# Three attention phases, MLP, gated text-image fusion, rotary attention and gated MLP

A Trainium2 kernel in raw Bass, and a series of changes to it. Each change is traced through the code, then its result is given.

The kernel works on 32 batches in 8 groups of 4: three attention phases, then an MLP, and then rounds that interleave the gated fusion, the rotary attention and the gated MLP of neighbouring groups. Each engine has its own instruction block, and only semaphore counts order the blocks. In the rounds the Tensor engine fills PSUM banks in the sequence given by `STEPS`; a use's place in that sequence is its slot, `ring_bank` maps the slot to a bank, and `p_use` counts the fills. Each filled bank is read by the Scalar engine if its use is in `BY_ACT` and by the Vector engine otherwise, and `a_use` and `d_use` count those reads; the `mg` banks are also read by the Scalar engine's `m_tanh`, which `m_th` counts. The steps in `EARLY` run between the MLP groups and after the last one and use only banks 4 and 7, while many SBUF buffers hold two groups under the index `g % 2`.

## The inputs

The reference program's inputs, by name, type and shape:

~~~text
x: float32 [32, 64, 128]
ctx_1024: float32 [32, 64, 128]
mask_SxS2_ik0: int32 [64, 64]
mask_Bx1x1xS2_if1: int32 [32, 1, 1, 64]
mask_Bx1xSxS2_ff0: float32 [32, 1, 64, 64]
L0_xattn_Wq: float32 [128, 128]
L0_xattn_bq: float32 [128]
L0_xattn_Wk: float32 [128, 128]
L0_xattn_bk: float32 [128]
L0_xattn_Wv: float32 [128, 128]
L0_xattn_bv: float32 [128]
L0_xattn_Wo: float32 [128, 128]
L0_xattn_bo: float32 [128]
L0_xattn_ln_gamma: float32 [128]
L0_xattn_ln_beta: float32 [128]
L1_xattn_self_wq: float32 [128, 128]
L1_xattn_self_bq: float32 [128]
L1_xattn_self_wk: float32 [128, 128]
L1_xattn_self_bk: float32 [128]
L1_xattn_self_wv: float32 [128, 128]
L1_xattn_self_bv: float32 [128]
L1_xattn_self_wo: float32 [128, 128]
L1_xattn_self_bo: float32 [128]
L1_xattn_cross_wq: float32 [128, 128]
L1_xattn_cross_bq: float32 [128]
L1_xattn_cross_wk: float32 [128, 128]
L1_xattn_cross_bk: float32 [128]
L1_xattn_cross_wv: float32 [128, 128]
L1_xattn_cross_bv: float32 [128]
L1_xattn_cross_wo: float32 [128, 128]
L1_xattn_cross_bo: float32 [128]
L1_xattn_ff_w1: float32 [128, 512]
L1_xattn_ff_b1: float32 [512]
L1_xattn_ff_w2: float32 [512, 128]
L1_xattn_ff_b2: float32 [128]
L1_xattn_n1_g: float32 [128]
L1_xattn_n1_b: float32 [128]
L1_xattn_n2_g: float32 [128]
L1_xattn_n2_b: float32 [128]
L1_xattn_n3_g: float32 [128]
L1_xattn_n3_b: float32 [128]
L2_xattn_Wt: float32 [128, 128]
L2_xattn_bt: float32 [128]
L2_xattn_Wv: float32 [128, 128]
L2_xattn_bv: float32 [128]
L2_xattn_Wg: float32 [128, 256]
L2_xattn_bg: float32 [128]
L2_xattn_gamma: float32 [128]
L2_xattn_beta: float32 [128]
L3_xattn_ln1_w: float32 [128]
L3_xattn_ln2_w: float32 [128]
L3_xattn_Wq: float32 [128, 1024]
L3_xattn_Wk: float32 [128, 256]
L3_xattn_Wv: float32 [128, 256]
L3_xattn_Wo: float32 [1024, 128]
L3_xattn_Wgate: float32 [128, 512]
L3_xattn_Wup: float32 [128, 512]
L3_xattn_Wdown: float32 [512, 128]
~~~

## The kernel

This version passes the check below. Parts that the changes do not touch are left out, as marked.

~~~python
from contextlib import ExitStack
import numpy as np
import concourse.bass as bass
from concourse import mybir
F32 = mybir.dt.float32
BF16 = mybir.dt.bfloat16
I32 = mybir.dt.int32
ALU = mybir.AluOpType
ACT = mybir.ActivationFunctionType
AX = mybir.AxisListType
B, S, D = 32, 64, 128
H, DH = 16, 8
GB = 4
GT = GB * S
NG = B // GB
NT = B * S // 128
TG = GT // 128
NPH = 3
NP = H // 2
FF = 512
FT = FF // 128
NKV, HD3 = 4, 64
NQ3 = H // 2
MASKED = -float(2 ** 60)
LN_EPS, RMS_EPS, Q_EPS = 1e-5, 1e-6, 1e-5
SC8 = float(DH) ** -0.5
CV = {n: i for i, n in enumerate(
    ["g0", "b0"] + [f"{k}{p}" for p in range(NPH) for k in ("bq", "bk", "bv")] + [f"b1_{i}" for i in range(FT)]
    + ["bt", "bvis", "bg", "ln1", "ln2"])}
RV = {n: i for i, n in enumerate(["bo0", "bo1", "bo2", "b2", "g1", "be1", "g2", "be2", "g3", "be3", "g4", "be4"])}
C_ID, C_E2, C_E1, C_H2, C_PAIR, C_ROPEQ, C_COS, C_SIN, C_END = 0, 128, 256, 384, 386, 394, 522, 586, 650
NK3 = NKV * HD3
S_BANK, PT_BANK, PV_BANK, A_BANK, B_BANK = (0, 1, 2), (3, 4), 5, 6, 7
S3_BANK, PT3_BANK, RING = (0, 1), 3, (6, 7, 4, 2)
def constants():
# ... lines 36 to 50 left out
    c[:, C_ROPEQ:C_ROPEQ + 2 * S] = np.tile(np.concatenate([cos, sin], 1), (2, 1)) * np.float32(HD3 ** -0.5)
# ... lines 52 to 54 left out
def build(nc, dr, out):
    with ExitStack() as ctx:
        def sb(name, shape, dt=F32):
            return ctx.enter_context(nc.sbuf_tensor(name, shape, dt))
        def sem(name):
            return ctx.enter_context(nc.semaphore(name))
# ... lines 61 to 148 left out
        rs3 = sb("rs3", [128, 2, 4])
        hn = sb("hn", [128, 2, 4, D])
        hn_t = sb("hn_t", [128, 2, 2 * GT])
        kc = sb("kc", [128, TG, NK3])
# ... lines 153 to 159 left out
        hm_t = in_t
        hm = a_tok
        sqm = y[:, 0, :, :]
        ssm = sb("ssm", [128, 2, TG])
        msm = sb("msm", [128, 2, TG])
        rsm = sb("rsm", [128, 2, TG])
        ps = ctx.enter_context(nc.psum_tensor("ps", [128, 8, 512], F32))
        ident = cst[:, C_ID:C_ID + 128]
        A, Bk, PV = ps[:, A_BANK, :], ps[:, B_BANK, :], ps[:, PV_BANK, :]
        def col(name):
            i = CV[name]
            return cv[:, i:i + 1]
        def row(name, n=TG):
            return rv[:, RV[name], :].unsqueeze(1).to_broadcast([128, n, D])
        names = """ld_x0 ld_x ld_small ld_rv ld_w0 ld_wa ld_ctx0 ld_ctx ld_w ld_m ld_w3 cst_bf quant q_sum q_abs q_gam q_gc ones_set vz pz
            ln0_mv ln0_ve ln0_r ln0 m_bias m3_split
            pe_in act_in pe_qk dve_l dve_k dve_r pe_v dve_v pe_s dve_max pe_sm act_exp pe_pt act_pt pe_pv act_ot
            pe_ot dve_rc dve_atok pe_at act_at pe_o pool_res dve_y dve_st dve_mv dve_ve pool_r dve_yn pool_yg pool_x
            f_in f_ine f_h f_g f_o f_y f_st f_mv f_ve f_r f_yn f_yg f_x f_res
            v_sum v_mean v_pe v_evac v_half g_max g_max2 g_exp g_er g_sc g_gp g_sig g_w g_f
            g_st g_mv g_ve g_r g_yn g_yg g_x
            h_sq h_ms h_r h_n p_use d_use a_use d_kr d_q s3 s3m s3x s3e s3s s3r s3n t3 t3e pv3 pv3e
            m_sq m_ms m_r m_n m_th st_out""".split()
        sm = {n: sem(n) for n in names}
        block = ctx.enter_context(nc.Block())
        STEPS = (
            (("l_in", 3), ("md", -3), ("in", 1), ("l_text", 3), ("q0", 1), ("q1", 1)),
            (("k", 1), ("q2", 1), ("q3", 1), ("l_gate", 3), ("q4", 1)),
            (("m_in", -2), ("q5", 1), ("mg0", -2), ("mu0", -2), ("kt", 1), ("q6", 1)),
            (("q7", 1), ("mg1", -2), ("mu1", -2), ("v", 1), ("out", -1), ("l_back", 3)),
        )
        ROUNDS = range(-3, NG + 3)
        EARLY = {3: ((-3, 0),), 4: ((-3, 1),), 5: ((-3, 2), (-3, 3)), 6: ((-2, 0), (-2, 1)), 7: ((-2, 2),), 8: ((-2, 3),)}
        NEARLY = 8
        BY_ACT = ("in", "l_in", "l_text", "l_gate", "l_back", "kt", "v", "m_in")
        def step(r, u):
            return [(what, r + d) for what, d in STEPS[u] if 0 <= r + d < NG]
        order = [use for r in ROUNDS for u in range(GB) for use in step(r, u)]
        slot = {use: n for n, use in enumerate(order)}
        def filled(what, g):
            return slot[what, g] + 1
        def ring_bank(n):
            return (4, 7)[n % 2] if n < NEARLY else RING[n % len(RING)]
        def before(n):
            return max((m for m in range(n) if ring_bank(m) == ring_bank(n)), default=None)
        def bank_of(what, g):
            return ps[:, ring_bank(slot[what, g]), :]
        def released(what, g):
            mine = what in BY_ACT
            return (sm["a_use" if mine else "d_use"],
                    sum((w in BY_ACT) == mine for w, _ in order[:slot[what, g] + 1]))
        NW = NPH * NG
        NS = NPH * B
        def v_slot(u, c, h2):
            return (u % 2) * 16 + (u // 2) * 8 + 2 * c + h2
        @block.sync
        def _(eng):
            x_v = dr["x_tok"].rearrange("(n p) d -> p n d", p=128)
            wa_v = wa[:, :, :, :].rearrange("p a b c -> p (a b c)")
            eng.dma_start(wa_v[:, 0:4 * 128], dr["wa"][:, 0:4 * 128]).then_inc(sm["ld_w0"], 16)
            eng.dma_start(x_all[:, 0:TG, :], x_v[:, 0:TG, :]).then_inc(sm["ld_x0"], 16)
            eng.dma_start(ctx_t[:, 0:GT], dr["ctx_t"][:, 0:GT]).then_inc(sm["ld_ctx0"], 16)
            eng.dma_start(x_all[:, TG:NT, :], x_v[:, TG:NT, :]).then_inc(sm["ld_x"], 16)
            eng.dma_start(ctx_t[:, GT:], dr["ctx_t"][:, GT:]).then_inc(sm["ld_ctx"], 16)
            eng.dma_start(wa_v[:, 4 * 128:], dr["wa"][:, 4 * 128:]).then_inc(sm["ld_wa"], 16)
# ... lines 225 to 231 left out
            for half in range(2):
                eng.dma_start(m3[half * S:(half + 1) * S, :, :], m3_src).then_inc(sm["ld_w3"], 16)
            eng.dma_start(ctx_tok[:, :, :], dr["ctx_tok"].rearrange("(n p) d -> p n d", p=128)).then_inc(sm["ld_w3"], 16)
            for t, n in ((wq3[:, :, :].rearrange("p a b -> p (a b)"), "wq3"),
                         (wk3[:, :], "wk3"),
# ... lines 237 to 241 left out
            for g in range(NG):
                eng.wait_ge(*released("md", g))
                eng.dma_start(o_v[:, TG * g:TG * g + TG, :], x_all[:, TG * g:TG * g + TG, :])\
                   .then_inc(sm["st_out"], 16)
# ... lines 246 to 248 left out
        def _(pe):
# ... lines 250 to 269 left out
            def kv_src(w):
                ph, g = divmod(w, NG)
                return in_t[:, w % 2, :] if ph == 1 else ctx_t[:, g * GT:g * GT + GT]
# ... lines 273 to 284 left out
            def project_v(w):
                ph = w // NG
                pe.wait_ge(sm["dve_k"], w + 1)
                for t in range(TG):
                    ins = mm(A[:, t * 128:t * 128 + 128], kv_src(w)[:, t * 128:t * 128 + 128], wa[:, ph, 2, :],
                             start=True, stop=True)
                ins.then_inc(sm["pe_v"], 1)
# ... lines 292 to 313 left out
            def subtract_max(t):
                pe.wait_ge(sm["dve_max"], t + 1)
                mm(ps[:, S_BANK[t % 3], :], idb[:, 0, :], negm[:, t % 4, :].unsqueeze(2).to_broadcast([128, NP, S]),
                   start=False, stop=True, skip_group_check=True).then_inc(sm["pe_sm"], 1)
            def transpose_probs(t):
                pe.wait_ge(sm["act_exp"], t + 1)
                if t >= 2:
                    pe.wait_ge(sm["act_pt"], t - 1)
                for c in range(4):
                    ins = nc.tensor.transpose(ps[:, PT_BANK[t % 2], c * 128:c * 128 + 128],
                                              probs[:, t % 2, c * 128:c * 128 + 128], ident)
                ins.then_inc(sm["pe_pt"], 1)
# ... lines 326 to 349 left out
            def out_features(w):
                pe.wait_ge(sm["dve_atok"], w + 1)
                for t in range(TG):
                    ins = nc.tensor.transpose(Bk[:, t * 128:t * 128 + 128], a_tok[:, w % 2, t, :], ident)
                ins.then_inc(sm["pe_at"], 1)
            def project_out(w):
                pe.wait_ge(sm["act_at"], w + 1)
                for t in range(TG):
                    ins = mm(Bk[:, t * 128:t * 128 + 128], a_t[:, w % 2, t * 128:t * 128 + 128], wa[:, w // NG, 3, :],
                             start=True, stop=True)
                ins.then_inc(sm["pe_o"], 1)
# ... lines 361 to 387 left out
            def mlp_in(g):
                pe.wait_ge(sm["pool_x"], NG + g + 1)
                for t in range(TG):
                    ins = nc.tensor.transpose(ps[:, PT_BANK[0], t * 128:t * 128 + 128], x_all[:, TG * g + t, :], ident)
                ins.then_inc(sm["f_in"], 1)
# ... lines 393 to 411 left out
            def part_in(what, g):
                if what == "in":
                    pe.wait_ge(sm["h_n"], g + 1)
                    src = [hn[:, g % 2, i, :] for i in range(4)]
                elif what == "m_in":
                    pe.wait_ge(sm["m_n"], g + 1)
                    src = [hm[:, g % 2, i, :] for i in range(TG)]
                elif what == "kt":
# ... lines 420 to 431 left out
            def part_q(g, i):
                if i == 0:
                    pe.wait_ge(*released("in", g))
                for j in range(2):
                    ins = mm(bank_of(f"q{i}", g)[:, j * GT:j * GT + GT], wq3[:, 2 * i + j, :], hn_t[:, g % 2, 0:GT],
                             start=True, stop=True, skip_group_check=True)
                return ins
            def part_kv(what, g):
                for i in range(TG):
                    ins = mm(bank_of(what, g)[:, i * NK3:i * NK3 + NK3], hn_t[:, g % 2, GT + i * 128:GT + i * 128 + 128],
                             (wk3 if what == "k" else wv3)[:, :], start=True, stop=True, skip_group_check=True)
                return ins
            def part_out(g):
                pe.wait_ge(sm["pv3e"], GB * (g + 1))
                for t in range(TG):
                    for i in range(8):
                        ins = mm(bank_of("out", g)[:, t * 128:t * 128 + 128], a3_t[:, g % 2, i, t * 128:t * 128 + 128],
                                 wo3[:, i, :], start=(i == 0), stop=(i == 7), skip_group_check=True)
                return ins
            def part_text(g):
                pe.wait_ge(*released("l_in", g))
                return mm(bank_of("l_text", g)[:, 0:GT], wl2[:, 0, :], xl_t[:, g % 2, :], start=True, stop=True)
            def part_gate(g):
                pe.wait_ge(*released("l_text", g))
                bank = bank_of("l_gate", g)
                for b in range(GB):
                    n = g * GB + b
                    mm(bank[:, GT + b * S:GT + b * S + S], vp[:, n:n + 1].to_broadcast([128, 128]),
                       tp_t[:, g % 2, b * S:b * S + S], start=True, stop=True, skip_group_check=True)
                return mm(bank[:, 0:GT], wl2[:, 2, :], tp_t[:, g % 2, :], start=True, stop=True, skip_group_check=True)
            def part_gate_up(g, j, i):
                if (j, i) == (0, 0):
                    pe.wait_ge(*released("m_in", g))
                for c in range(2):
                    f = 2 * i + c
                    ins = mm(bank_of(("mg", "mu")[j] + str(i), g)[:, c * GT:c * GT + GT], wg3[:, j, f * 128:f * 128 + 128],
                             hm_t[:, g % 2, :], start=True, stop=True, skip_group_check=True)
                return ins
            def part_down(g):
                pe.wait_ge(*released("mu1", g))
                for t in range(TG):
                    for i in range(FT):
                        ins = mm(bank_of("md", g)[:, t * 128:t * 128 + 128], h3[:, i, t * 128:t * 128 + 128], wd3[:, i, :],
                                 start=(i == 0), stop=(i == FT - 1), skip_group_check=True)
                return ins
            def fill(what, g):
# ... lines 478 to 498 left out
                else:
                    ins = part_gate_up(g, "gu".index(what[1]), int(what[2]))
                ins.then_inc(sm["p_use"], 1)
            def scores3(t):
                g, u = divmod(t, GB)
                gs = g % 2
                bank = ps[:, S3_BANK[t % 2], :]
                if u == 0:
                    pe.wait_ge(sm["d_q"], NQ3 * (g + 1))
                    pe.wait_ge(*released("kt", g))
                if t >= 2:
                    pe.wait_ge(sm["s3x"], t - 1)
# ... lines 511 to 514 left out
                for a in range(2):
                    for m in range(4):
                        h, c = (m % 2) * S, (2 * a + m // 2) * 128
                        ins = mm(bank[h:h + S, c:c + 128], q3[:, gs, u, 4 * a + m, :],
                                 k3[:, gs, u, 2 * a:2 * a + 2, :], start=False, stop=True, skip_group_check=True)
                ins.then_inc(sm["s3"], 1)
            def transpose3(t):
                pe.wait_ge(sm["s3n"], t + 1)
                if t >= 1:
                    pe.wait_ge(sm["t3e"], t)
                for c in range(4):
                    ins = nc.tensor.transpose(ps[:, PT3_BANK, c * 128:c * 128 + 128],
                                              probs[:, t % 2, c * 128:c * 128 + 128], ident)
                ins.then_inc(sm["t3"], 1)
# ... lines 529 to 576 left out
        def _(act):
            A_ = nc.scalar.activation
# ... lines 579 to 582 left out
            act.wait_ge(sm["ld_small"], 32)
            A_(idb[:, :, :].rearrange("p a b -> p (a b)"), cst[:, 0:384], ACT.Copy).then_inc(sm["cst_bf"], 1)
            def evac_in(w):
                ph = w // NG
                act.wait_ge(sm["pe_in"], w + 1)
                if ph == 0:
                    ins = A_(in_t[:, w % 2, :], A[:, 0:GT], ACT.Identity, bias=col("b0"), scale=col("g0"))
                else:
                    ins = A_(in_t[:, w % 2, :], A[:, 0:GT], ACT.Copy)
                ins.then_inc(sm["act_in"], 1)
            def exps(t):
                act.wait_ge(sm["pe_sm"], t + 1)
                A_(probs[:, t % 2, :], ps[:, S_BANK[t % 3], :], ACT.Exp, scale=SC8).then_inc(sm["act_exp"], 1)
            def evac_pt(t):
                act.wait_ge(sm["pe_pt"], t + 1)
                A_(probs_t[:, t % 2, :], ps[:, PT_BANK[t % 2], :], ACT.Copy).then_inc(sm["act_pt"], 1)
            def evac_ot(t):
                w, u = divmod(t, GB)
                act.wait_ge(sm["pe_pv"], t + 1)
                c = (u % 2) * S
                A_(o_t[:, w % 2, u // 2, :, c:c + S], PV[:, u * 128:u * 128 + 128].rearrange("p (h q) -> p h q", h=2),
                   ACT.Copy).then_inc(sm["act_ot"], 1)
            def evac_at(w):
                act.wait_ge(sm["pe_at"], w + 1)
                A_(a_t[:, w % 2, :], Bk[:, 0:GT], ACT.Identity, bias=col(f"bv{w // NG}")).then_inc(sm["act_at"], 1)
            evac_in(0)
            for t in range(NS + 8):
# ... lines 610 to 621 left out
            def f_in(g):
                act.wait_ge(sm["f_in"], g + 1)
                A_(in_t[:, g % 2, :], ps[:, PT_BANK[0], 0:GT], ACT.Copy).then_inc(sm["f_ine"], 1)
            def l2_exp(g):
                gs = g % 2
                act.wait_ge(sm["g_max2"], g + 1)
                act.wait_ge(*released("l_gate", g))
                if g >= 2:
                    act.wait_ge(sm["g_f"], g - 1)
                for b in range(GB):
                    ins = A_(ex[:, gs, b, :], agp[:, gs, GT + b * S:GT + b * S + S], ACT.Exp, bias=agm2[:, gs, b:b + 1],
                             scale=2.0, accum_out=exs[:, gs, b:b + 1])
                ins.then_inc(sm["g_exp"], 1)
            def l2_tanh(g):
                act.wait_ge(sm["g_gp"], g + 1)
                if g >= 2:
                    act.wait_ge(sm["g_w"], g - 1)
                A_(gate[:, g % 2, :], gp[:, g % 2, :], ACT.Tanh, bias=bgh[:, :], scale=0.5).then_inc(sm["g_sig"], 1)
            def sq3(g):
                if g >= 2:
                    act.wait_ge(sm["h_n"], g - 1)
                act.wait_ge(sm["g_x"], g + 1)
                for i in range(4):
                    src = x_all[:, TG * g + i, :] if i < 2 else ctx_tok[:, TG * g + i - 2, :]
                    n = 4 * g + i
                    if n >= 2:
                        act.wait_ge(sm["h_sq"], n - 1)
                    A_(sq[:, i % 2, :], src, ACT.Square, accum_out=ss3[:, g % 2, i:i + 1]).then_inc(sm["h_sq"], 1)
            def m_sq(g):
                act.wait_ge(*released("out", g))
                if g >= 2:
                    act.wait_ge(sm["m_n"], g - 1)
                for i in range(TG):
                    n = TG * g + i
                    if n >= 2:
                        act.wait_ge(sm["m_sq"], n - 1)
                    A_(sqm[:, i % 2, :], x_all[:, n, :], ACT.Square, accum_out=ssm[:, g % 2, i:i + 1]).then_inc(sm["m_sq"], 1)
            def read(what, g):
                bank = bank_of(what, g)
                gs = g % 2
                act.wait_ge(sm["p_use"], filled(what, g))
                if what == "in":
                    ins = A_(hn_t[:, gs, :], bank, ACT.Copy, scale=col("ln1"))
                elif what == "m_in":
                    ins = A_(hm_t[:, gs, :], bank[:, 0:GT], ACT.Copy, scale=col("ln2"))
                elif what == "l_in":
                    if g >= 2:
                        act.wait_ge(sm["g_f"], g - 1)
                    ins = A_(xl_t[:, gs, :], bank[:, 0:GT], ACT.Copy)
                elif what == "l_text":
                    ins = A_(tp_t[:, gs, :], bank[:, 0:GT], ACT.Identity, bias=col("bt"))
                elif what == "l_gate":
                    if g >= 2:
                        act.wait_ge(sm["g_gp"], g - 1)
                    ins = A_(agp[:, gs, :], bank, ACT.Copy)
                elif what == "l_back":
                    if g >= 2:
                        act.wait_ge(sm["g_yn"], g - 1)
                    ins = A_(fused[:, gs, :], bank[:, 0:GT], ACT.Copy)
                elif what == "kt":
                    for j in range(2):
                        ins = A_(k3[j * S:j * S + S, gs, :, j::2, :].rearrange("p b a k -> p a b k"),
                                 bank[j * S:j * S + S, :].rearrange("p (a b k) -> p a b k", b=GB, k=S), ACT.Copy)
                else:
                    src = bank.rearrange("p (t a j d) -> p j t a d", t=TG, a=2, j=2)
                    dst = v3[:, gs, :, :, :].rearrange("p (t i) a (j d) -> p i j t a d", i=2, j=2)
                    for j in range(2):
                        for i in range(2):
                            ins = A_(dst[j * S:j * S + S, i, j], src[i * S:i * S + S, j], ACT.Copy)
                ins.then_inc(sm["a_use"], 1)
            def m_tanh(g, i):
                act.wait_ge(sm["p_use"], filled(f"mg{i}", g))
                A_(th[i], bank_of(f"mg{i}", g), ACT.Tanh, scale=0.5).then_inc(sm["m_th"], 1)
            def exps3(t):
                act.wait_ge(sm["s3x"], t + 1)
                A_(p3[:, t % 3, :], p3[:, t % 3, :], ACT.Exp).then_inc(sm["s3e"], 1)
            def evac_t3(t):
                act.wait_ge(sm["t3"], t + 1)
                A_(probs_t[:, t % 2, :], ps[:, PT3_BANK, :], ACT.Copy).then_inc(sm["t3e"], 1)
            def evac_pv3(t):
                g, u = divmod(t, GB)
                act.wait_ge(sm["pv3"], t + 1)
                if g >= 2 and u == 0:
                    act.wait_ge(sm["p_use"], filled("out", g - 2))
                A_(a3_t[:, g % 2, :, u * S:u * S + S], PV.rearrange("p (a q) -> p a q", q=S), ACT.Copy)\
                    .then_inc(sm["pv3e"], 1)
            def batch_step(r, u):
                t = GB * r + u
                uses = step(r, u)
                if 0 <= t < B:
                    exps3(t)
                if u == 0 and 0 <= r - 2 < NG:
                    m_sq(r - 2)
                if u == 2 and 0 <= r + 3 < NG:
                    l2_exp(r + 3)
                if u == 3 and 0 <= r + 3 < NG:
                    l2_tanh(r + 3)
                for n in range(6):
                    if n < len(uses):
                        what, g = uses[n]
                        if what in ("mg0", "mg1"):
                            m_tanh(g, int(what[2]))
                        elif what in BY_ACT:
                            read(what, g)
                    if n == 1 and 0 <= t - 2 < B:
                        evac_t3(t - 2)
                    if n == 3 and 0 <= t - 3 < B:
                        evac_pv3(t - 3)
                if u == 2 and 0 <= r + 2 < NG:
                    sq3(r + 2)
            act.wait_ge(sm["v_sum"], 1)
            A_(vmean[:, :], vpool[:, :], ACT.Copy, scale=1.0 / S).then_inc(sm["v_mean"], 1)
            act.wait_ge(sm["v_pe"], 1)
            A_(vp[:, :], ps[:, 0, 0:B], ACT.Identity, bias=col("bvis")).then_inc(sm["v_evac"], 1)
            act.wait_ge(sm["v_pe"], 2)
            A_(gv[:, :], ps[:, 1, 0:B], ACT.Copy).then_inc(sm["v_evac"], 1)
            f_in(0)
            for g in range(NG):
                if g >= 2:
                    act.wait_ge(sm["f_o"], g - 1)
                for i in range(FT):
                    bank = ((0, 1), (2, 5))[g % 2][i // 2]
                    if i % 2 == 0:
                        act.wait_ge(sm["f_h"], 2 * g + i // 2 + 1)
                    ins = A_(h_t[:, g % 2, i, :], ps[:, bank, (i % 2) * GT:(i % 2) * GT + GT], ACT.Gelu, bias=col(f"b1_{i}"))
                    if i % 2:
                        ins.then_inc(sm["f_g"], 1)
                if g + 1 < NG:
                    f_in(g + 1)
                for early in EARLY.get(g, ()):
                    batch_step(*early)
            for early in EARLY[NG]:
                batch_step(*early)
            act.wait_ge(sm["vz"], 1)
# ... lines 756 to 759 left out
        def _(dve):
            V = nc.vector
# ... lines 762 to 765 left out
            n = 0
            for args in ((qg[:, 0, :], PV[:, 0:4], 1.0 / (D * D), None, ALU.mult),
                         (qg[:, 1, :], qg[:, 0, :], Q_EPS, None, ALU.add),
                         (qg[:, 2, :], qg[:, 1, :], 0.5, None, ALU.mult),
                         (qg[:, 3, :], qg[:, 1, :], -0.5, None, ALU.mult)):
# ... lines 771 to 786 left out
            def ln0(g):
                dve.wait_ge(sm["ld_x" if g else "ld_x0"], 16)
                if g >= 2:
                    dve.wait_ge(sm["ln0"], g - 1)
                for t in range(TG):
                    V.bn_stats(st[:, g % 2, t, :], x_all[:, TG * g + t, :]).then_inc(sm["ln0_mv"], 1)
                for t in range(TG):
                    dve.wait_ge(sm["ln0_mv"], 4 * g + 1 + t)
                    V.bn_aggr(mv[:, g % 2, t, :], st[:, g % 2, t, :]).then_inc(sm["ln0_mv"], 1)
                dve.wait_ge(sm["ln0_mv"], 4 * g + 4)
                V.tensor_scalar(veps[:, g % 2, :], mv[:, g % 2, :, 1], LN_EPS, None, ALU.add).then_inc(sm["ln0_ve"], 1)
            def ln0_norm(g):
                dve.wait_ge(sm["ln0_r"], g + 1)
                for t in range(TG):
                    ins = V.tensor_scalar(xn_all[:, TG * g + t, :], x_all[:, TG * g + t, :], mv[:, g % 2, t, 0:1],
                                          rstd[:, g % 2, t:t + 1], ALU.subtract, ALU.mult)
                ins.then_inc(sm["ln0"], 1)
            def masks():
                dve.wait_ge(sm["ld_m"], 48)
                V.tensor_scalar(bself[:, :], mself[:, :], 0.0, MASKED, ALU.is_equal, ALU.mult)
                V.tensor_scalar(bcross[:, :], mcross[:, :], 0.0, MASKED, ALU.is_equal, ALU.mult).then_inc(sm["m_bias"], 1)
            def evac_qk(w):
                ph, ws = w // NG, w % 2
                dve.wait_ge(sm["pe_qk"], w + 1)
                for j in range(2):
                    V.tensor_scalar(l_op[:, ws, :, j, :], A[:, 0:GT].rearrange("p (b q) -> p b q", q=S), col(f"bq{ph}"),
                                    cst[:, C_H2 + j:C_H2 + j + 1], ALU.add, ALU.mult)
                V.tensor_scalar(k_t[:, ws, :], A[:, GT:2 * GT], col(f"bk{ph}"), None, ALU.add).then_inc(sm["dve_k"], 1)
                dve.wait_ge(sm["dve_k"], w + 1)
                for p in range(NP):
# ... lines 817 to 832 left out
            def smax(t):
                dve.wait_ge(sm["pe_s"], t + 1)
                if t >= 4:
                    dve.wait_ge(sm["pe_sm"], t - 3)
                V.tensor_reduce(negm[:, t % 4, :], ps[:, S_BANK[t % 3], :].rearrange("p (a k) -> p a k", k=S), AX.X,
                                ALU.max, negate=True).then_inc(sm["dve_max"], 1)
            def norm_tok(w):
# ... lines 840 to 846 left out
                V.tensor_tensor(a_tok[:, ws, :, :].rearrange("p t (m j d) -> p (t m) j d", j=2, d=DH),
                                b4[:, :, 0:16].rearrange("p m (j d) -> p m j d", d=DH),
                                rden[:, ws, :, :].unsqueeze(3).to_broadcast([128, 16, 2, DH]), ALU.mult)\
                    .then_inc(sm["dve_atok"], 1)
            def layer_norm(src, n, s, gs, st=st, mv=mv, veps=veps):
                for t in range(TG):
                    V.bn_stats(st[:, gs, t, :], src(t)).then_inc(sm[s + "st"], 1)
                for t in range(TG):
                    dve.wait_ge(sm[s + "st"], TG * n + t + 1)
                    V.bn_aggr(mv[:, gs, t, :], st[:, gs, t, :]).then_inc(sm[s + "mv"], 1)
                dve.wait_ge(sm[s + "mv"], TG * n + TG)
                V.tensor_scalar(veps[:, gs, :], mv[:, gs, :, 1], LN_EPS, None, ALU.add).then_inc(sm[s + "ve"], 1)
            def residual(w):
                ph, g = divmod(w, NG)
# ... lines 861 to 868 left out
                n = w - NG
                V.tensor_tensor(y[:, ws, :, :], src, resb[:, ws, :, :], ALU.add).then_inc(sm["dve_y"], 1)
                dve.wait_ge(sm["dve_y"], w + 1)
                layer_norm(lambda t: y[:, ws, t, :], n, "dve_", ws)
# ... lines 873 to 933 left out
            NL = 2 * NG
            def l2_max(g):
                gs = g % 2
                dve.wait_ge(*released("l_gate", g))
                V.tensor_reduce(agm[:, gs, :], agp[:, gs, GT:2 * GT].rearrange("p (b k) -> p b k", k=S), AX.X, ALU.max)\
                    .then_inc(sm["g_max"], 1)
                dve.wait_ge(sm["g_max"], g + 1)
                V.tensor_scalar(agm2[:, gs, :], agm[:, gs, :], -2.0, None, ALU.mult).then_inc(sm["g_max2"], 1)
            def l2_gate(g):
                gs = g % 2
                dve.wait_ge(sm["g_exp"], g + 1)
                V.reciprocal(exr[:, gs, :], exs[:, gs, :]).then_inc(sm["g_er"], 1)
                dve.wait_ge(sm["g_er"], g + 1)
                V.tensor_tensor(gvr[:, gs, :], exr[:, gs, :], gv[:, g * GB:g * GB + GB], ALU.mult)
                V.tensor_tensor(vpr[:, gs, :], exr[:, gs, :], vph[:, g * GB:g * GB + GB], ALU.mult).then_inc(sm["g_sc"], 1)
                dve.wait_ge(sm["g_sc"], g + 1)
                if g >= 2:
                    dve.wait_ge(sm["g_sig"], g - 1)
                for b in range(GB):
                    ins = V.scalar_tensor_tensor(gp[:, gs, b * S:b * S + S], ex[:, gs, b, :], gvr[:, gs, b:b + 1],
                                                 agp[:, gs, b * S:b * S + S], ALU.mult, ALU.add)
                ins.then_inc(sm["g_gp"], 1)
            def l2_fuse(g):
                gs = g % 2
                dve.wait_ge(sm["g_sig"], g + 1)
                V.scalar_tensor_tensor(wvis[:, gs, :], gate[:, gs, :], 1.0, ex[:, gs, :, :].rearrange("p b k -> p (b k)"),
                                       ALU.add, ALU.mult).then_inc(sm["g_w"], 1)
                dve.wait_ge(sm["g_w"], g + 1)
                if g >= 2:
                    dve.wait_ge(sm["p_use"], filled("l_back", g - 2))
                for b in range(GB):
                    ins = V.scalar_tensor_tensor(fus[:, gs, b * S:b * S + S], wvis[:, gs, b * S:b * S + S],
                                                 vpr[:, gs, b:b + 1], xl_t[:, gs, b * S:b * S + S], ALU.mult, ALU.add)
                ins.then_inc(sm["g_f"], 1)
            def l2_stats(g):
                dve.wait_ge(*released("l_back", g))
                layer_norm(lambda t: fused[:, g % 2, t * 128:t * 128 + 128], g, "g_", g % 2, st2, mv2, veps2)
            def l2_norm(g):
                gs = g % 2
                dve.wait_ge(sm["g_r"], g + 1)
                if g >= 2:
                    dve.wait_ge(sm["g_x"], g - 1)
                for t in range(TG):
                    ins = V.tensor_scalar(yn2[:, gs, t, :], fused[:, gs, t * 128:t * 128 + 128], mv2[:, gs, t, 0:1],
                                          rstd2[:, gs, t:t + 1], ALU.subtract, ALU.mult)
                ins.then_inc(sm["g_yn"], 1)
            def rms_mean(g):
                dve.wait_ge(sm["h_sq"], 4 * g + 4)
                V.tensor_scalar(ms3[:, g % 2, :], ss3[:, g % 2, :], 1.0 / D, RMS_EPS, ALU.mult, ALU.add)\
                    .then_inc(sm["h_ms"], 1)
            def rms(g):
                gs = g % 2
                dve.wait_ge(sm["h_r"], g + 1)
                if g >= 2:
                    dve.wait_ge(sm["p_use"], filled("in", g - 2))
                for i in range(4):
                    src = x_all[:, TG * g + i, :] if i < 2 else ctx_tok[:, TG * g + i - 2, :]
                    ins = V.tensor_scalar(hn[:, gs, i, :], src, rs3[:, gs, i:i + 1], None, ALU.mult)
                ins.then_inc(sm["h_n"], 1)
            def m_rms_mean(g):
                dve.wait_ge(sm["m_sq"], TG * g + TG)
                V.tensor_scalar(msm[:, g % 2, :], ssm[:, g % 2, :], 1.0 / D, RMS_EPS, ALU.mult, ALU.add)\
                    .then_inc(sm["m_ms"], 1)
            def m_rms(g):
                dve.wait_ge(sm["m_r"], g + 1)
                if g >= 2:
                    dve.wait_ge(sm["p_use"], filled("m_in", g - 2))
                for i in range(TG):
                    ins = V.tensor_scalar(hm[:, g % 2, i, :], x_all[:, TG * g + i, :], rsm[:, g % 2, i:i + 1], None, ALU.mult)
                ins.then_inc(sm["m_n"], 1)
            def read_q(g, i):
                if g >= 2 and i == 0:
                    dve.wait_ge(sm["s3"], GB * (g - 1))
                tab = cst[:, C_ROPEQ:C_ROPEQ + 2 * S].rearrange("p (c q) -> p c q", c=2).unsqueeze(2)\
                    .to_broadcast([128, 2, GB, S])
                return V.tensor_tensor(qc[:, i % 2, :, :, :], bank_of(f"q{i}", g).rearrange("p (c b q) -> p c b q", c=2, b=GB),
                                       tab, ALU.mult)
            def sum_q(g, i):
                dve.wait_ge(*released(f"q{i}", g))
                V.tensor_tensor(q3[:, g % 2, :, i, :], qc[:, i % 2, 0, :, :], qc[:, i % 2, 1, :, :], ALU.add)\
                    .then_inc(sm["d_q"], 1)
            def read_k(g):
                half = HD3 // 2
                k = bank_of("k", g).rearrange("p (n d) -> p n d", d=HD3)
                kcv = kc[:, :, :].rearrange("p t (n d) -> p (t n) d", d=HD3)
                ksv = ks[:, :, :].rearrange("p t (n d) -> p (t n) d", d=HD3)
                n = TG * NKV
                V.tensor_tensor(kcv, k, cst[:, C_COS:C_COS + HD3].unsqueeze(1).to_broadcast([128, n, HD3]), ALU.mult)
# ... lines 1022 to 1026 left out
            def sum_k(g):
                dve.wait_ge(*released("k", g))
                V.tensor_tensor(kc[:, :, :], kc[:, :, :], ks[:, :, :], ALU.add).then_inc(sm["d_kr"], 1)
            def read_x(what, g):
                xs = x_all[:, TG * g:TG * g + TG, :]
                return V.tensor_tensor(xs, bank_of(what, g)[:, 0:GT].rearrange("p (t d) -> p t d", d=D), xs, ALU.add)
            def read_gate(g, i):
                dve.wait_ge(sm["m_th"], 2 * g + i + 1)
                return V.scalar_tensor_tensor(th[i], th[i], 1.0, bank_of(f"mg{i}", g), ALU.add, ALU.mult)
            def read_up(g, i):
                dve.wait_ge(*released(f"mg{i}", g))
                return V.scalar_tensor_tensor(h3[:, 2 * i:2 * i + 2, :].rearrange("p n q -> p (n q)"), th[i], 0.5,
                                              bank_of(f"mu{i}", g), ALU.mult, ALU.mult)
            def read(what, g):
                dve.wait_ge(sm["p_use"], filled(what, g))
                if what[0] == "q":
                    ins = read_q(g, int(what[1]))
                elif what == "k":
                    ins = read_k(g)
                elif what in ("out", "md"):
                    ins = read_x(what, g)
                elif what[1] == "g":
                    ins = read_gate(g, int(what[2]))
                else:
                    ins = read_up(g, int(what[2]))
                ins.then_inc(sm["d_use"], 1)
                if what == "k":
                    sum_k(g)
                elif what[0] == "q":
                    sum_q(g, int(what[1]))
            def smax3(t):
                bank = ps[:, S3_BANK[t % 2], :].rearrange("p (a k) -> p a k", k=S)
                dve.wait_ge(sm["s3"], t + 1)
                if t >= 3:
                    dve.wait_ge(sm["s3n"], t - 2)
                V.tensor_reduce(mx3[:, t % 3, :], bank, AX.X, ALU.max).then_inc(sm["s3m"], 1)
                dve.wait_ge(sm["s3m"], t + 1)
                V.tensor_tensor(p3[:, t % 3, :].rearrange("p (a k) -> p a k", k=S), bank,
                                mx3[:, t % 3, :].unsqueeze(2).to_broadcast([128, NP, S]), ALU.subtract)\
                    .then_inc(sm["s3x"], 1)
            def sum3(t):
                dve.wait_ge(sm["s3e"], t + 1)
                V.tensor_reduce(sm3[:, t % 3, :], p3[:, t % 3, :].rearrange("p (a k) -> p a k", k=S), AX.X, ALU.add)\
                    .then_inc(sm["s3s"], 1)
                dve.wait_ge(sm["s3s"], t + 1)
                V.reciprocal(rc3[:, t % 3, :], sm3[:, t % 3, :]).then_inc(sm["s3r"], 1)
            def batch_step(r, u):
                t = GB * r + u
                uses = step(r, u)
                if 0 <= t < B:
                    smax3(t)
                if u == 1 and 0 <= r + 2 < NG:
                    l2_norm(r + 2)
                for n in range(6):
                    if n < len(uses) and uses[n][0] not in BY_ACT:
                        read(*uses[n])
                    if n == 2 and 0 <= t - 1 < B:
                        sum3(t - 1)
                    if n == 3 and u == 1 and 0 <= r - 2 < NG:
                        m_rms(r - 2)
                    if n == 3 and u == 3 and 0 <= r + 3 < NG:
                        l2_fuse(r + 3)
                if u == 0 and 0 <= r + 2 < NG:
                    l2_stats(r + 2)
                if u == 0 and 0 <= r - 2 < NG:
                    m_rms_mean(r - 2)
                if u == 1 and 0 <= r + 3 < NG:
                    l2_max(r + 3)
                if u == 2 and 0 <= r + 3 < NG:
                    l2_gate(r + 3)
                if u == 2 and 0 <= r + 2 < NG:
                    rms_mean(r + 2)
                if u == 3 and 0 <= r + 2 < NG:
                    rms(r + 2)
            dve.wait_ge(sm["v_evac"], 2)
            V.tensor_scalar(vph[:, :], vp[:, :], 0.5, None, ALU.mult)
            V.tensor_scalar(bgh[:, :], col("bg"), 0.5, None, ALU.mult).then_inc(sm["v_half"], 1)
            dve.wait_ge(sm["v_half"], 1)
            for g in range(NG):
                gs = g % 2
                dve.wait_ge(sm["f_o"], g + 1)
                dve.wait_ge(sm["f_res"], g + 1)
                V.tensor_tensor(y[:, gs, :, :], ps[:, A_BANK, 0:GT].rearrange("p (t d) -> p t d", d=D),
                                resb[:, gs, :, :], ALU.add).then_inc(sm["f_y"], 1)
                dve.wait_ge(sm["f_y"], g + 1)
                layer_norm(lambda t: y[:, gs, t, :], g, "f_", gs)
                dve.wait_ge(sm["f_r"], g + 1)
                if g >= 2:
                    dve.wait_ge(sm["f_yg"], g - 1)
                else:
                    dve.wait_ge(sm["pool_yg"], NL - 1 + g)
                for t in range(TG):
                    ins = V.tensor_scalar(yn[:, gs, t, :], y[:, gs, t, :], mv[:, gs, t, 0:1], rstd[:, gs, t:t + 1],
                                          ALU.subtract, ALU.mult)
                ins.then_inc(sm["f_yn"], 1)
                for early in EARLY.get(g + 1, ()):
                    batch_step(*early)
            for r in ROUNDS[2:]:
# ... lines 1125 to 1127 left out
        def _(pool):
            P = nc.gpsimd
            def rsqrt(dst, src, n, done):
                P.tensor_tensor(dst, src, neghalf[:, 0:n], ALU.pow).then_inc(done, 1)
            P.memset(neghalf[:, :], -0.5).then_inc(sm["pz"], 1)
            P.memset(v_bd[:, :, :, :], 0.0).then_inc(sm["pz"], 1)
# ... lines 1134 to 1137 left out
            def ln0_r(g):
                pool.wait_ge(sm["ln0_ve"], g + 1)
                rsqrt(rstd[:, g % 2, :], veps[:, g % 2, :], TG, sm["ln0_r"])
# ... lines 1141 to 1153 left out
            def affine(ve, r, done_yn, yg_s, x_s, n, g, gs, gamma, beta):
                pool.wait_ge(ve, n + 1)
                rsqrt(rstd[:, gs, :], veps[:, gs, :], TG, r)
                scale_shift(done_yn, yg_s, x_s, n, g, gs, gamma, beta, yn, yg)
            def scale_shift(done_yn, yg_s, x_s, n, g, gs, gamma, beta, yn, yg):
                pool.wait_ge(done_yn, n + 1)
                P.tensor_tensor(yg[:, gs, :, :], yn[:, gs, :, :], row(gamma), ALU.mult).then_inc(yg_s, 1)
                pool.wait_ge(yg_s, n + 1)
                P.tensor_tensor(x_all[:, TG * g:TG * g + TG, :], yg[:, gs, :, :], row(beta), ALU.add).then_inc(x_s, 1)
            ln0_r(0)
            ln0_r(1)
# ... lines 1165 to 1217 left out
_OUT = (B, S, D)
def kernel(**inputs):
    import concourse.bacc as bacc
    from concourse.bass_utils import run_bass_kernel_spmd as run
    def i(name):
        return np.asarray(inputs[name])
    def heads(a):
        return a.reshape(4, 2, 2, DH, -1).transpose(2, 0, 1, 3, 4).reshape(128, -1)
    def swap(a):
        return a.reshape(D, -1, 2, HD3 // 2)[:, :, ::-1].reshape(D, -1)
    def pairs(a):
        return a.reshape(D, 2, 2, 4, HD3).transpose(0, 1, 3, 2, 4).reshape(D, NQ3, 2 * HD3)
    def p_first(a, t):
        return a.reshape(t, 128, -1).transpose(1, 0, 2).reshape(128, -1)
# ... lines 1232 to 1259 left out
    dram = {n: nc.dram_tensor("in_" + n, a.shape, mybir.dt.from_np(a.dtype), kind="ExternalInput").ap()
            for n, a in arrays.items()}
    out = nc.dram_tensor("result", (B * S, D), F32, kind="ExternalOutput").ap()
# ... lines 1263 to 1266 left out
~~~

## The check

Each version is built for the chip and then run in the instruction-level simulator with its race detector on. The run must end, and the outputs must be finite and agree with the reference within bounds. A version can fail by a data race (a PSUM bank conflict among them), a semaphore race, a deadlock, NaN or inf, wrong values, a read of memory that it has not written, or a refusal by the build. The simulator fills memory that was never written with NaN and refuses most reads of bytes that still belong to an earlier tile.

## Change 1, to the kernel above

~~~diff
--- before.py
+++ after.py
@@ -183,14 +183,14 @@
         sm = {n: sem(n) for n in names}
         block = ctx.enter_context(nc.Block())
         STEPS = (
-            (("l_in", 3), ("md", -3), ("in", 1), ("l_text", 3), ("q0", 1), ("q1", 1)),
-            (("k", 1), ("q2", 1), ("q3", 1), ("l_gate", 3), ("q4", 1)),
-            (("m_in", -2), ("q5", 1), ("mg0", -2), ("mu0", -2), ("kt", 1), ("q6", 1)),
-            (("q7", 1), ("mg1", -2), ("mu1", -2), ("v", 1), ("out", -1), ("l_back", 3)),
+            (("l_in", 3), ("md", -3), ("in", 1), ("l_text", 3), ("q0", 1), ("l_back", 2), ("q1", 1)),
+            (("k", 1), ("q2", 1), ("q3", 1), ("l_gate", 3), ("q4", 1), ("m_in", -2)),
+            (("mg0", -2), ("mu0", -2), ("q5", 1), ("kt", 1), ("q6", 1)),
+            (("q7", 1), ("mg1", -2), ("mu1", -2), ("v", 1), ("out", -1)),
         )
         ROUNDS = range(-3, NG + 3)
-        EARLY = {3: ((-3, 0),), 4: ((-3, 1),), 5: ((-3, 2), (-3, 3)), 6: ((-2, 0), (-2, 1)), 7: ((-2, 2),), 8: ((-2, 3),)}
-        NEARLY = 8
+        EARLY = {2: ((-3, 0),), 3: ((-3, 1),), 4: ((-3, 2),), 5: ((-3, 3),), 6: ((-2, 0),), 7: ((-2, 1),), 8: ((-2, 2), (-2, 3))}
+        NEARLY = 7
         BY_ACT = ("in", "l_in", "l_text", "l_gate", "l_back", "kt", "v", "m_in")
         def step(r, u):
             return [(what, r + d) for what, d in STEPS[u] if 0 <= r + d < NG]
@@ -656,6 +656,22 @@
                     if n >= 2:
                         act.wait_ge(sm["m_sq"], n - 1)
                     A_(sqm[:, i % 2, :], x_all[:, n, :], ACT.Square, accum_out=ssm[:, g % 2, i:i + 1]).then_inc(sm["m_sq"], 1)
+            def rms(g):
+                gs = g % 2
+                act.wait_ge(sm["h_r"], g + 1)
+                if g >= 2:
+                    act.wait_ge(sm["p_use"], filled("in", g - 2))
+                for i in range(4):
+                    src = x_all[:, TG * g + i, :] if i < 2 else ctx_tok[:, TG * g + i - 2, :]
+                    ins = A_(hn[:, gs, i, :], src, ACT.Copy, scale=rs3[:, gs, i:i + 1])
+                ins.then_inc(sm["h_n"], 1)
+            def m_rms(g):
+                act.wait_ge(sm["m_r"], g + 1)
+                if g >= 2:
+                    act.wait_ge(sm["p_use"], filled("m_in", g - 2))
+                for i in range(TG):
+                    ins = A_(hm[:, g % 2, i, :], x_all[:, TG * g + i, :], ACT.Copy, scale=rsm[:, g % 2, i:i + 1])
+                ins.then_inc(sm["m_n"], 1)
             def read(what, g):
                 bank = bank_of(what, g)
                 gs = g % 2
@@ -712,23 +728,27 @@
                     exps3(t)
                 if u == 0 and 0 <= r - 2 < NG:
                     m_sq(r - 2)
-                if u == 2 and 0 <= r + 3 < NG:
-                    l2_exp(r + 3)
-                if u == 3 and 0 <= r + 3 < NG:
-                    l2_tanh(r + 3)
-                for n in range(6):
+                for n in range(7):
+                    if ("m_in", r - 2) in uses and n == min(2, uses.index(("m_in", r - 2))):
+                        m_rms(r - 2)
                     if n < len(uses):
                         what, g = uses[n]
                         if what in ("mg0", "mg1"):
                             m_tanh(g, int(what[2]))
                         elif what in BY_ACT:
                             read(what, g)
+                    if n == 0 and u == 2 and 0 <= r + 3 < NG:
+                        l2_exp(r + 3)
+                    if n == 1 and u == 3 and 0 <= r + 3 < NG:
+                        l2_tanh(r + 3)
                     if n == 1 and 0 <= t - 2 < B:
                         evac_t3(t - 2)
                     if n == 3 and 0 <= t - 3 < B:
                         evac_pv3(t - 3)
                 if u == 2 and 0 <= r + 2 < NG:
                     sq3(r + 2)
+                if u == 3 and 0 <= r + 2 < NG:
+                    rms(r + 2)
             act.wait_ge(sm["v_sum"], 1)
             A_(vmean[:, :], vpool[:, :], ACT.Copy, scale=1.0 / S).then_inc(sm["v_mean"], 1)
             act.wait_ge(sm["v_pe"], 1)
@@ -981,26 +1001,10 @@
                 dve.wait_ge(sm["h_sq"], 4 * g + 4)
                 V.tensor_scalar(ms3[:, g % 2, :], ss3[:, g % 2, :], 1.0 / D, RMS_EPS, ALU.mult, ALU.add)\
                     .then_inc(sm["h_ms"], 1)
-            def rms(g):
-                gs = g % 2
-                dve.wait_ge(sm["h_r"], g + 1)
-                if g >= 2:
-                    dve.wait_ge(sm["p_use"], filled("in", g - 2))
-                for i in range(4):
-                    src = x_all[:, TG * g + i, :] if i < 2 else ctx_tok[:, TG * g + i - 2, :]
-                    ins = V.tensor_scalar(hn[:, gs, i, :], src, rs3[:, gs, i:i + 1], None, ALU.mult)
-                ins.then_inc(sm["h_n"], 1)
             def m_rms_mean(g):
                 dve.wait_ge(sm["m_sq"], TG * g + TG)
                 V.tensor_scalar(msm[:, g % 2, :], ssm[:, g % 2, :], 1.0 / D, RMS_EPS, ALU.mult, ALU.add)\
                     .then_inc(sm["m_ms"], 1)
-            def m_rms(g):
-                dve.wait_ge(sm["m_r"], g + 1)
-                if g >= 2:
-                    dve.wait_ge(sm["p_use"], filled("m_in", g - 2))
-                for i in range(TG):
-                    ins = V.tensor_scalar(hm[:, g % 2, i, :], x_all[:, TG * g + i, :], rsm[:, g % 2, i:i + 1], None, ALU.mult)
-                ins.then_inc(sm["m_n"], 1)
             def read_q(g, i):
                 if g >= 2 and i == 0:
                     dve.wait_ge(sm["s3"], GB * (g - 1))
@@ -1077,13 +1081,11 @@
                     smax3(t)
                 if u == 1 and 0 <= r + 2 < NG:
                     l2_norm(r + 2)
-                for n in range(6):
+                for n in range(7):
                     if n < len(uses) and uses[n][0] not in BY_ACT:
                         read(*uses[n])
                     if n == 2 and 0 <= t - 1 < B:
                         sum3(t - 1)
-                    if n == 3 and u == 1 and 0 <= r - 2 < NG:
-                        m_rms(r - 2)
                     if n == 3 and u == 3 and 0 <= r + 3 < NG:
                         l2_fuse(r + 3)
                 if u == 0 and 0 <= r + 2 < NG:
@@ -1096,8 +1098,6 @@
                     l2_gate(r + 3)
                 if u == 2 and 0 <= r + 2 < NG:
                     rms_mean(r + 2)
-                if u == 3 and 0 <= r + 2 < NG:
-                    rms(r + 2)
             dve.wait_ge(sm["v_evac"], 2)
             V.tensor_scalar(vph[:, :], vp[:, :], 0.5, None, ALU.mult)
             V.tensor_scalar(bgh[:, :], col("bg"), 0.5, None, ALU.mult).then_inc(sm["v_half"], 1)
~~~

The change moves `rms` and `m_rms` from the Vector to the Scalar engine, reorders `STEPS`, shifts `EARLY` and `NEARLY`, and places `l2_exp` and `l2_tanh` inside the use loop. Two things are to be checked: whether every ring use issued during `EARLY` has a slot below `NEARLY`, and whether every wait around the moved `l_back`, `rms` and `m_rms` is met by work that no engine has queued behind it.

`EARLY` issues steps (-3, 0) to (-2, 3). Under the filter `0 <= r + d < NG`, round -3 keeps `l_in`, `l_text` and `l_gate` of group 0. Round -2 keeps `l_in` and `l_text` of group 1, `l_back` of group 0 and `l_gate` of group 1. These seven uses hold slots 0 to 6, all below `NEARLY = 7`, so they stay in banks 4 and 7. Slot 7, `l_in` of group 2, belongs to round -1.

`l2_fuse(g)` runs in step (g-3, 3), ahead of `l_back` in (g-2, 0). The chain then goes forward: `l2_stats` in (g-2, 0), `l2_norm` in (g-2, 1), `sq3` and `rms_mean` in (g-2, 2), `rms` in (g-2, 3), `in` in (g-1, 0). `m_sq` and `m_rms_mean` stand in (g+2, 0), and `m_rms` in (g+2, 1) at index `min(2, ...)`, never behind `m_in`.

`filled("in", g - 2)` and `filled("m_in", g - 2)` name fills from one round and two rounds earlier, in steps (g-3, 0) and (g, 1), which protects `hn` and `hm`. Both loops run `range(7)`, so `q1` at index 6 is read. `m_rms` waits for work of earlier steps, `rms` for the `h_r` that Pool raises first in the same step, behind the `rms_mean` of the step before, and `l2_exp` and `l2_tanh` still follow the `l2_max` and `l2_gate` of the step before. `l2_stats`, `rms_mean` and `m_rms_mean` wait for work of their own step, but stand behind the use loop.

Verdict: it passes the check.

Result: the version passed the check.

## Change 2, to the kernel above

~~~diff
--- before.py
+++ after.py
@@ -723,6 +723,10 @@
                             m_tanh(g, int(what[2]))
                         elif what in BY_ACT:
                             read(what, g)
+                    if n == 0 and u == 2 and 0 <= r + 3 < NG:
+                        l2_exp(r + 3)
+                    if n == 1 and u == 3 and 0 <= r + 3 < NG:
+                        l2_tanh(r + 3)
                     if n == 1 and 0 <= t - 2 < B:
                         evac_t3(t - 2)
                     if n == 3 and 0 <= t - 3 < B:
~~~

The change adds calls of `l2_exp` and `l2_tanh` inside the use loop of the Scalar engine's `batch_step`, with the calls ahead of that loop kept. Two things are to be checked: whether the counts of `g_exp` and `g_sig` that `l2_gate` and `l2_fuse` wait for stand for that group's own results, and whether `ex`, `exs` and `gate` stay unwritten while the Vector engine reads them.

`l2_exp` ends with `ins.then_inc(sm["g_exp"], 1)`, and a step with `u == 2` now calls it ahead of the loop and again at `n == 0`. Group 0 alone brings `g_exp` to 2, the count that `l2_gate(1)` waits for. `l2_tanh` doubles `g_sig` for `l2_fuse(1)` in the same way. From group 1 on, neither count stands for the group's own results.

Group 0 is handled in step (-3, 2). The shifts there are -2 and 1, so its use list is empty and the second call follows the first directly. Each call writes `ex[:, 0, b, :]` for b = 0 to 3. The second call waits for `g_max2` at 1 and `released("l_gate", 0)`, which is `a_use` at 3; the first call has already waited for both, and neither counts an Exp.

The Trainium skill's "ScalarE: Activation LUTs" page states that back-to-back ACTIVATEs overlap, so issue order gives no completion. The repeated write of `ex` is a data race, met in round -3 before group 1's count matters. Its values are equal; the doubled count is what could let a later group's results be read too early.

Verdict: it fails with a data race.

Result: the version failed with a data race.

~~~text
RaceCondition: Single-core race (core 0)
WRITE(ex) without proper synchronization with prior op WRITE(ex) which is Activation instruction #378, but this WRITE is only synchronized with Activation instructions through #372.
Prior Instruction I-5097 : ACT Activation wait:S[a_use]>=3 out=[dt.float32@ex_set:[[512, 128], [1, 64]], dt.float32@exs_set:[[8, 128], [1, 1]]] in=[dt.float32@o_t_set+256:[[1024, 128], [1, 64]], dt.float32@agm2_set:[[8, 128], [1, 1]], 2, 0] func=ActivationFunctionType.Exp 
Current Instruction I-5103 : ACT Activation wait:S[a_use]>=3 out=[dt.float32@ex_set:[[512, 128], [1, 64]], dt.float32@exs_set:[[8, 128], [1, 1]]] in=[dt.float32@o_t_set+256:[[1024, 128], [1, 64]], dt.float32@agm2_set:[[8, 128], [1, 1]], 2, 0] func=ActivationFunctionType.Exp 
~~~

## Change 3, on top of change 1

~~~diff
--- before.py
+++ after.py
@@ -728,9 +728,11 @@
                     exps3(t)
                 if u == 0 and 0 <= r - 2 < NG:
                     m_sq(r - 2)
-                for n in range(7):
-                    if ("m_in", r - 2) in uses and n == min(2, uses.index(("m_in", r - 2))):
-                        m_rms(r - 2)
+                if u == 2 and 0 <= r + 3 < NG:
+                    l2_exp(r + 3)
+                if u == 3 and 0 <= r + 3 < NG:
+                    l2_tanh(r + 3)
+                for n in range(6):
                     if n < len(uses):
                         what, g = uses[n]
                         if what in ("mg0", "mg1"):
~~~

The change puts calls of `l2_exp` and `l2_tanh` ahead of the use loop in the Scalar engine's `batch_step`, shortens that loop to six, and removes its call of `m_rms`. Two things are to be checked: whether `m_n` reaches the count that `part_in` waits for in every group, and whether `g_exp` and `g_sig` each rise exactly once per group.

`part_in` holds `m_in` with `pe.wait_ge(sm["m_n"], g + 1)`. In the version it starts from, the Scalar engine's `batch_step` calls `m_rms` once per group in rounds 2 to 9, and each call raises `m_n` by one. The diff removes that call, so the wait for `m_in` of group 0 in step (2, 1) loses its increment. Shortening the loop costs the Scalar engine nothing: index 6 is `q1`, which is not in `BY_ACT`.

`l2_exp` is now called ahead of the loop for `u == 2`, while the loop still calls it at `n == 0`. In step (-3, 2) the shifts -2 and 1 leave no uses, so `l2_exp(0)` runs twice in succession. Both calls write `ex[:, 0, b, :]` for b = 0 to 3. The second waits for `g_max2` at 1 and `a_use` at 3, the count after `l_in`, `l_text` and `l_gate` of group 0; the first call has already waited for both.

No wait covers the first call's Exp instructions, so the second write of `ex` is a data race. It comes in round -3, five rounds before the missing `m_n`. `g_exp` and `g_sig` also rise twice per group.

Verdict: it fails with a data race.

Result: the version failed with a data race.

~~~text
RaceCondition: Single-core race (core 0)
WRITE(ex) without proper synchronization with prior op WRITE(ex) which is Activation instruction #373, but this WRITE is only synchronized with Activation instructions through #367.
Prior Instruction I-5088 : ACT Activation wait:S[a_use]>=3 out=[dt.float32@ex_set:[[512, 128], [1, 64]], dt.float32@exs_set:[[8, 128], [1, 1]]] in=[dt.float32@o_t_set+256:[[1024, 128], [1, 64]], dt.float32@agm2_set:[[8, 128], [1, 1]], 2, 0] func=ActivationFunctionType.Exp 
Current Instruction I-5094 : ACT Activation wait:S[a_use]>=3 out=[dt.float32@ex_set:[[512, 128], [1, 64]], dt.float32@exs_set:[[8, 128], [1, 1]]] in=[dt.float32@o_t_set+256:[[1024, 128], [1, 64]], dt.float32@agm2_set:[[8, 128], [1, 1]], 2, 0] func=ActivationFunctionType.Exp 
~~~
